# A change to a kernel

A Trainium2 kernel in raw Bass. Each change is traced through the code before it is run; then its result is given, and at the end why.

## The inputs

From the reference program:

~~~python
kernel_name = 'mk_conv_attn_hybrid_d2_conv_nhwc256_f9d7fa'
~~~

The reference program's inputs, by name, type and shape:

~~~text
x: float32 [4, 56, 56, 256]
L0_conv_Wq: float32 [256, 32]
L0_conv_bq: float32 [32]
L0_conv_Wk: float32 [256, 32]
L0_conv_bk: float32 [32]
L0_conv_Wv: float32 [256, 256]
L0_conv_bv: float32 [256]
L0_conv_rpb: float32 [8, 13, 13]
L0_conv_Wp: float32 [256, 256]
L0_conv_bp: float32 [256]
L1_attn_w_qkv: float32 [256, 768]
L1_attn_b_qkv: float32 [768]
L1_attn_w_out: float32 [256, 256]
L1_attn_b_out: float32 [256]
L1_ffn_gate_w: float32 [256, 8]
L1_ffn_gate_b: float32 [8]
L1_ffn_w1: float32 [8, 256, 1024]
L1_ffn_b1: float32 [8, 1024]
L1_ffn_w2: float32 [8, 1024, 256]
L1_ffn_b2: float32 [8, 256]
~~~

## The kernel

This version passes the check below. Parts that the changes do not touch are left out, as marked.

~~~python
from contextlib import ExitStack
import numpy as np
import concourse.bass as bass
from concourse import mybir
F32 = mybir.dt.float32
F32R = mybir.dt.float32r
U32 = mybir.dt.uint32
U8 = mybir.dt.uint8
ALU = mybir.AluOpType
ACT = mybir.ActivationFunctionType
AX_X = mybir.AxisListType.X
B, H, W, C = 4, 56, 56, 256
N = H * W
T = B * N
TT = 112
NT = N // TT
GW = 4 * TT
NG = N // GW
CC = C // 128
NH, HD, LR = 8, 32, 4
K7 = 7
RPB = 2 * K7 - 1
SUB = W // K7
HT = N // NH
TR = HT // H
QT = 29
# ... lines 27 to 31 left out
KT = (N + 127) // 128
KTAIL = N - 128 * (KT - 1)
# ... lines 34 to 39 left out
class Count:
    def __init__(self, eng, sem, base):
        self.eng, self.sem, self.base, self.n = eng, sem, base, 0
    def after(self, instruction):
        self.n += 1
        instruction.then_inc(self.sem, 1)
        self.eng.wait_ge(self.sem, self.base + self.n)
def inverse_root(dve, ch, out, variance, eps, spread, rooted, n):
    dve.tensor_scalar(out, variance, eps, None, ALU.add).then_inc(spread, 1)
    dve.wait_ge(rooted, n)
    ch.after(dve.reciprocal(out, out))
def root(act, out, spread, rooted, n):
    act.wait_ge(spread, n)
    act.activation(out, out, ACT.Sqrt).then_inc(rooted, 1)
def layer0_project(nc, A, S):
    with ExitStack() as ctx:
        def sb(name, shape, dt=F32):
            return ctx.enter_context(nc.sbuf_tensor("p0_" + name, shape, dt))
        def sem(name):
            return ctx.enter_context(nc.semaphore("p0_" + name))
        idn = sb("idn", [TT, TT])
# ... lines 61 to 63 left out
        bqk = sb("bqk", [64, 1])
        sqk = sb("sqk", [64, 1])
        bvb = sb("bvb", [TT, C])
        xs = sb("xs", [TT, NT, C])
        xT = sb("xT", [128, CC, N])
        stats = sb("stats", [128, CC, NG, 6])
        mv = sb("mv", [128, CC, 2])
# ... lines 71 to 73 left out
        rstd = sb("rstd", [128, CC])
        tmp = sb("tmp", [64, 2, GW])
        qkh = sb("qkh", [64, N], F32R)
        qkl = sb("qkl", [64, N], F32R)
        vs = sb("vs", [TT, NT, C])
        idle = sb("idle", [128, 2])
# ... lines 80 to 82 left out
        PS = ctx.enter_context(nc.psum_tensor("p0_ps", [128, 8, 512], F32))
        consts, loaded, turned, copied = sem("consts"), sem("loaded"), sem("turned"), sem("copied")
        stat, grouped, normed, chain = sem("stat"), sem("grouped"), sem("normed"), sem("chain")
        qk_made, qk_read, qk_split = sem("qk_made"), sem("qk_read"), sem("qk_split")
        v_made, v_read, stored, image_done = sem("v_made"), sem("v_read"), sem("stored"), sem("image_done")
        spread, rooted = sem("spread"), sem("rooted")
        rpb_loaded, filled, negated = sem("rpb_loaded"), sem("far_filled"), sem("rpb_negated")
        tables_filled, placed, tiled = sem("tables_filled"), sem("rows_placed"), sem("tiles_placed")
        CHAIN = 5 + NG
        block = ctx.enter_context(nc.Block())
# ... lines 93 to 178 left out
        def _(act):
            with act.Fori(0, B) as b:
                for k in range(CC * NG):
                    g, c = divmod(k, CC)
                    act.wait_ge(turned, b * (CC * NG) + k + 1)
                    act.activation(xT[:, c, GW * g:GW * g + GW], PS[:, k % 4, 0:GW], ACT.Copy).then_inc(copied, 1)
                root(act, rstd[:, :], spread, rooted, b + 1)
                act.wait_ge(image_done, b + 1)
# ... lines 187 to 228 left out
def layer0_attend(nc, A, S):
    with ExitStack() as ctx:
        def sb(name, shape, dt=F32):
            return ctx.enter_context(nc.sbuf_tensor("n0_" + name, shape, dt))
        def sem(name):
            return ctx.enter_context(nc.semaphore("n0_" + name))
        PAD = TR
        KW = 8 * W
        U = 4 * QT
        NLOAD = 16 * (16 + 16 + SUB)
        INVERT, NORM, TURN, COPY, MIX, READ = 2, 3, 4, 5, 9, 14
        NSM, NP, NPT = 4, 6, 12
        BS, BT, BO = 0, 3, 6
        idn = sb("idn", [TT, TT])
        bias = sb("bias", [TT, 4, 5, KW])
# ... lines 244 to 249 left out
        vt = sb("vt", [TT, 4 * NT, HD])
# ... lines 251 to 256 left out
        yT = sb("yT", [128, N])
        PS = ctx.enter_context(nc.psum_tensor("n0_ps", [128, 8, 512], F32))
        consts, zeroed, bias_done = sem("consts"), sem("zeroed"), sem("bias_done")
        bias_loaded = [sem("bias_loaded0"), sem("bias_loaded1")]
        loaded, queries_placed, keys_placed = sem("loaded"), sem("queries_placed"), sem("keys_placed")
        values_placed, scored, maxed = sem("values_placed"), sem("scored"), sem("maxed")
        exped, inverted, normed, turned = sem("exped"), sem("inverted"), sem("normed"), sem("turned")
        copied, mixed, out_read, stored = sem("copied"), sem("mixed"), sem("out_read"), sem("stored")
        steps = sem("steps")
        kv = [first_key_row(r) for r in range(QT)]
        block = ctx.enter_context(nc.Block())
        @block.sync
        def _(sp):
            def load(g, b, it):
# ... lines 271 to 274 left out
                for hh in range(4):
                    tok = g * (4 * HT) + hh * HT
                    for term in range(4):
                        rows = slice(32 * hh + 4 * term, 32 * hh + 4 * term + 4)
# ... lines 279 to 284 left out
                for s in range(SUB):
                    src = S["v0"][b, g * (4 * HT):(g + 1) * (4 * HT), HD * s:HD * s + HD]
# ... lines 287 to 313 left out
        def _(pe):
            pe.wait_ge(consts, 16)
            with pe.Fori(0, 2 * B) as it:
                pe.wait_ge(keys_placed, it + 1)
                pe.wait_ge(queries_placed, it + 1)
                for n in range(4 * QT + MIX):
                    if n < U:
# ... lines 321 to 323 left out
                        rows = slice(32 * hh, 32 * hh + 16)
# ... lines 325 to 354 left out
        def _(dve):
            def read_out(it, r):
# ... lines 357 to 359 left out
                t0, t1 = (7, 14) if r == 0 else (0, 7) if r == QT - 1 else (0, 14)
# ... lines 361 to 366 left out
            with dve.Fori(0, 2) as g:
# ... lines 368 to 373 left out
                dve.sem_inc(steps, 1)
                with dve.Fori(0, B) as b:
                    it = g * B + b
                    dve.wait_ge(loaded, (it + 1) * NLOAD)
                    dve.tensor_copy(qp[:, :].rearrange("p (r s t) -> p r s t", r=QT, s=SUB),
                                    qn[:, :, :].rearrange("p s (r t) -> p r s t", r=QT)).then_inc(queries_placed, 1)
                    for n in range(4 * (QT - 1) + READ + 1):
                        if n < U:
# ... lines 382 to 385 left out
                            dve.sem_inc(steps, 1)
# ... lines 387 to 390 left out
                        if NORM <= n < U + NORM:
                            m = n - NORM
                            dve.wait_ge(inverted, it * U + m + 1)
                            dve.tensor_scalar(P[:, m % NP, :], P[:, m % NP, :], rc[:, m % 8:m % 8 + 1], None,
                                              ALU.mult).then_inc(normed, 1)
                        if INVERT <= n < U + INVERT:
                            m = n - INVERT
                            dve.wait_ge(exped, it * U + m + 1)
                            dve.reciprocal(rc[:, m % 8:m % 8 + 1], rs[:, m % 8:m % 8 + 1]).then_inc(inverted, 1)
                        if n >= READ and (n - READ) % 4 == 0:
                            read_out(it, (n - READ) // 4)
        @block.scalar
        def _(act):
            with act.Fori(0, 2 * B) as it:
                act.wait_ge(loaded, (it + 1) * NLOAD)
                act.activation(vt[:, :, :], vn[:, :, :], ACT.Copy).then_inc(values_placed, 1)
                for n in range(U + COPY):
                    if n < U:
                        act.wait_ge(maxed, it * U + n + 1)
                        if n >= NP:
                            act.wait_ge(turned, it * U + n - NP + 1)
                        act.activation(P[:, n % NP, :], sm[:, n % NSM, :], ACT.Exp, bias=mx[:, n % 8:n % 8 + 1],
                                       scale=-1.0, accum_out=rs[:, n % 8:n % 8 + 1]).then_inc(exped, 1)
                    if n >= COPY:
                        m = n - COPY
                        act.wait_ge(turned, it * U + m + 1)
                        if m >= NPT and m % 4 == 0:
                            act.wait_ge(mixed, it * QT + (m - NPT) // 4 + 1)
                        act.activation(PTs[:, m % NPT, :], PS[0:TT, BT + m % 3, 0:KW], ACT.Copy).then_inc(copied, 1)
                act.wait_ge(mixed, (it + 1) * QT)
        @block.gpsimd
        def _(pool):
            with pool.Fori(0, 2 * B) as it:
                pool.wait_ge(loaded, (it + 1) * NLOAD)
                pool.sem_inc(steps, 1)
                pool.tensor_copy(kp[:, :, :], kn[:, :, :]).then_inc(keys_placed, 1)
                pool.wait_ge(scored, (it + 1) * U)
def layer0_output(nc, A, S):
    with ExitStack() as ctx:
        def sb(name, shape, dt=F32):
            return ctx.enter_context(nc.sbuf_tensor("o0_" + name, shape, dt))
# ... lines 432 to 597 stand in the diff
            return ctx.enter_context(nc.sbuf_tensor("a1_" + name, shape, dt))
        def sem(name):
            return ctx.enter_context(nc.semaphore("a1_" + name))
        QUADS = 2 * B
        STEPS = NG * KT
        MX = 4 * KT * NG
        HMX = KT * NG
        PAIRS = KT // 2
        SUMS = PAIRS + 1
        HS = 4 * STEPS
        LAG = 5
        RING, MAXES = 5, 3
        HEAD_STEPS = 42
        idn = sb("idn", [128, 128])
        ones = sb("ones", [128, HD])
        qp = sb("qp", [98, 4, N], F32R)
        kp = sb("kp", [98, 4, N], F32R)
        hq = sb("hq", [96, N], F32R)
        hk = sb("hk", [96, N], F32R)
        vt = sb("vt", [128, KT, 128])
# ... lines 618 to 622 left out
        P = sb("P", [128, 2 * RING, 2, GW])
        added2 = sb("added2", [128, 6, 2, GW])
        sums = sb("sums", [128, GW])
        y = sb("y", [128, 2, GW])
        yo = sb("yo", [128, 2, GW])
        PS = ctx.enter_context(nc.psum_tensor("a1_ps", [128, 8, 512], F32))
        MAX, MIX, SUM = 3, 6, 7
        consts, cleared, loaded, head_loaded = sem("consts"), sem("cleared"), sem("loaded"), sem("head_loaded")
        keyed, topped, chain, top_turned = sem("keyed"), sem("topped"), sem("chain"), sem("top_turned")
        neg_stored, neg_loaded = sem("neg_stored"), sem("neg_loaded")
        scored, exped, added, mixed, summed = sem("scored"), sem("exped"), sem("added"), sem("mixed"), sem("summed")
# ... lines 634 to 636 left out
        steps = sem("steps")
        CHAIN = 5
        KGROUPS = [(5 * u, min(5 * u + 5, KT)) for u in range(KT // 5)]
        LOADS = 3 * NG + 3 * len(KGROUPS) + len(KGROUPS) + 1
        def rows_of(t):
            return 128 if t < KT - 1 else KTAIL
# ... lines 643 to 652 left out
        block = ctx.enter_context(nc.Block())
        @block.sync
        def _(sp):
            def load_q(m, j):
                for term in range(3):
                    sp.dma_start(qp[32 * term:32 * term + 32, :, GW * j:GW * j + GW].bitcast(F32),
                                 S["q1"][(0, 0, 1)[term], m].rearrange("(h d) n -> d h n", d=HD)
                                 [:, :, GW * j:GW * j + GW]).then_inc(loaded, 16)
            def load_kv(m, u):
                t0, t1 = KGROUPS[u]
                c0, c1 = 128 * t0, min(128 * t1, N)
                for term in range(3):
                    sp.dma_start(kp[32 * term:32 * term + 32, :, c0:c1].bitcast(F32),
# ... lines 666 to 674 stand in the diff
                sp.dma_start(S["neg"][1], negl[:, :].bitcast(F32)).then_inc(neg_stored, 16)
                sp.wait_ge(neg_stored, (m + 1) * 32)
                sp.dma_start(qp[96:98, :, :].bitcast(F32),
                             S["neg"].rearrange("u (h t) p -> u h (t p)", h=4)[:, :, 0:N]).then_inc(neg_loaded, 16)
            def store_y(q, j):
                sp.wait_ge(divided, q * NG + j + 1)
                sp.dma_start(S["y1T"][q, :, GW * j:GW * j + GW], yo[:, j % 2, :]).then_inc(stored[j % 2], 16)
            def quad(q, more):
                m = q + 1
                for n in range(STEPS + 1):
                    if more and n in (1, HEAD_STEPS, 2 * HEAD_STEPS, 3 * HEAD_STEPS):
                        hh = n // HEAD_STEPS
                        sp.wait_ge(keyed, m * MX + HMX * hh)
                        for term in range(3):
                            rows = slice(32 * term, 32 * term + 32)
                            head = slice(HD * hh, HD * hh + HD)
                            sp.dma_start(hq[rows, :].bitcast(F32), S["q1"][(0, 0, 1)[term], m, head, :])\
                              .then_inc(head_loaded, 16)
                            sp.dma_start(hk[rows, :].bitcast(F32), S["k1"][(0, 1, 0)[term], m, head, :])\
# ... lines 694 to 705 left out
            sp.dma_start(idn[:, :], A["eye"]).then_inc(consts, 16)
# ... lines 707 to 717 left out
        def _(pe):
            def product_for_maximum(m, i, q_of, k_of):
# ... lines 720 to 724 left out
                pe.matmul(PS[0:rows_of(t), MAX + i % MAXES, 0:GW], q_of(hh)[:, 128 * t:128 * t + rows_of(t)],
                          k_of(hh)[:, GW * k:GW * k + GW], start=True, stop=True).then_inc(keyed, 1)
            def turn_maxima(m):
                pe.wait_ge(chain, m * CHAIN + 2)
                pe.transpose(PS[0:4 * KT, MAX + 1, 0:128], top[:, :], idn[:, :]).then_inc(top_turned, 1)
            def mix(q, n):
                j, t = divmod(n, KT)
                rows = rows_of(t)
# ... lines 733 to 735 left out
                if rows < 128:
                    pe.sem_inc(steps, 1)
# ... lines 738 to 741 left out
                if t == KT - 1:
# ... lines 743 to 745 left out
                    last.then_inc(summed, 1)
# ... lines 747 to 802 left out
        def _(dve):
# ... lines 804 to 862 left out
        def _(act):
# ... lines 864 to 873 left out
            def quad(q):
                for n in range(STEPS):
                    t = n % KT
                    for hh in range(4):
                        pair = hh // 2
                        if n >= RING and hh % 2 == 0:
                            j0, t0 = divmod(n - RING, KT)
# ... lines 881 to 901 left out
        def _(pool):
            with pool.Fori(0, QUADS) as q:
                for j in range(NG):
                    for u in range(PAIRS):
                        for pair in range(2):
                            n = KT * j + 2 * u
                            a = 2 * (PAIRS * j + u) + pair
                            if pair == 0 and a >= 6:
                                before = PAIRS * j + u - 3
                                pool.wait_ge(summed, q * (SUMS * NG) + sum_number(before // PAIRS, before % PAIRS))
                            pool.wait_ge(exped, q * HS + 4 * (n + 1) + 2 * pair + 2)
                            pool.tensor_tensor(added2[:, a % 6, :, :], P[:, (2 * n + pair) % (2 * RING), :, :],
                                               P[:, (2 * n + 2 + pair) % (2 * RING), :, :], ALU.add).then_inc(added, 1)
                pool.wait_ge(summed, (q + 1) * (SUMS * NG))
def layer1_output(nc, A, S):
    with ExitStack() as ctx:
        def sb(name, shape, dt=F32):
            return ctx.enter_context(nc.sbuf_tensor("o1_" + name, shape, dt))
        def sem(name):
            return ctx.enter_context(nc.semaphore("o1_" + name))
        idn = sb("idn", [TT, TT])
# ... lines 923 to 926 left out
        yT = sb("yT", [128, CC, N])
        ts = sb("ts", [TT, NT, C])
        xn = sb("xn", [TT, 4, C])
        xT = sb("xT", [128, CC, N])
        stats = sb("stats", [TT, NT, 6])
        mv = sb("mv", [TT, NT, 2])
        rstd = sb("rstd", [TT, NT])
        lg = sb("lg", [TT, NT, EXP])
        zero = sb("zero", [1, C])
        idle = sb("idle", [TT, 2])
        spread, rooted = sem("spread"), sem("rooted")
        PS = ctx.enter_context(nc.psum_tensor("o1_ps", [128, 8, 512], F32))
        consts, loaded, made, summed, normed = sem("consts"), sem("loaded"), sem("made"), sem("summed"), sem("normed")
        turned, copied, chain, gated, gate_read = sem("turned"), sem("copied"), sem("chain"), sem("gated"), sem("gate_read")
        zeroed, zero_stored, stored, image_done = sem("zeroed"), sem("zero_stored"), sem("stored"), sem("image_done")
        CHAIN = 4
        block = ctx.enter_context(nc.Block())
# ... lines 944 to 996 left out
        def _(act):
            with act.Fori(0, B) as b:
                root(act, rstd[:, :], spread, rooted, b + 1)
                for k in range(CC * NG):
                    g, c = divmod(k, CC)
                    act.wait_ge(turned, b * (CC * NG) + k + 1)
                    act.activation(xT[:, c, GW * g:GW * g + GW], PS[:, 4 + k % 4, 0:GW], ACT.Copy).then_inc(copied, 1)
                act.wait_ge(image_done, b + 1)
# ... lines 1005 to 1038 left out
def route(nc, A, S):
    with ExitStack() as ctx:
        def sb(name, shape, dt=F32):
            return ctx.enter_context(nc.sbuf_tensor("r_" + name, shape, dt))
        def sem(name):
            return ctx.enter_context(nc.semaphore("r_" + name))
        J = B * NT
# ... lines 1046 to 1061 left out
        before = sb("before", [TT, EXP, J])
        zeros = sb("zeros", [TT, J])
        token = sb("token", [TT, J])
        rows = sb("rows", [TT, J, 2])
        empty = sb("empty", [112, SLOTS // 112, 2])
        PS = ctx.enter_context(nc.psum_tensor("r_ps", [128, 4, 512], F32))
        loaded, chain, told, counted, shifted = sem("loaded"), sem("chain"), sem("told"), sem("counted"), sem("shifted")
        exped, table_cleared, scattered = sem("exped"), sem("table_cleared"), sem("scattered")
        emptied, placed = sem("emptied"), sem("placed")
        block = ctx.enter_context(nc.Block())
# ... lines 1072 to 1076 left out
        def _(sp):
            for dst, src in ((lg[:, :, :], S["logits"]), (back[:, :], A["back"]), (first[:, :], A["first"]),
                             (upper[:, :], A["upper"]), (token[:, :], A["token"])):
                sp.dma_start(dst, src).then_inc(loaded, 16)
            sp.wait_ge(emptied, 2)
            sp.dma_start(S["table"].rearrange("(p a) b -> p a b", p=112), empty[:, :, :]).then_inc(table_cleared, 16)
            sp.wait_ge(table_cleared, 16)
        @block.gpsimd
        def _(pool):
            pool.memset(empty[:, :, 0], float(T)).then_inc(emptied, 1)
            pool.memset(empty[:, :, 1], 0.0).then_inc(emptied, 1)
            pool.wait_ge(table_cleared, 16)
            pool.wait_ge(placed, 1)
            for j in range(J):
                pool.indirect_dma_start(out=S["table"], out_offset=bass.IndirectOffsetOnAxis(ap=slotu[:, j:j + 1], axis=0),
                                        in_=rows[:, j, :], in_offset=None, bounds_check=SLOTS - 1,
                                        oob_is_err=False).then_inc(scattered, 16)
            pool.wait_ge(scattered, 16 * J)
        @block.scalar
        def _(act):
            act.wait_ge(shifted, 1)
            act.activation(e2[:, :, :], e2[:, :, :], ACT.Exp).then_inc(exped, 1)
        @block.tensor
        def _(pe):
            pe.wait_ge(told, 1)
            for half in range(2):
                cols = hot[:, :, :].rearrange("p j e -> p (j e)")[:, half * HALF:half * HALF + HALF]
                pe.matmul(PS[0:TT, half, 0:HALF], upper[:, :], cols, start=True, stop=True).then_inc(counted, 1)
                pe.matmul(PS[0:TT, 2 + half, 0:HALF], ones[:, :], cols, start=True, stop=True).then_inc(counted, 1)
# ... lines 1106 to 1147 left out
def experts(nc, A, S):
    with ExitStack() as ctx:
        def sb(name, shape, dt=F32):
            return ctx.enter_context(nc.sbuf_tensor("e_" + name, shape, dt))
        def sem(name):
            return ctx.enter_context(nc.semaphore("e_" + name))
        FB = FF // 128
        ST = (CAP + 127) // 128
        STAIL = CAP - 128 * (ST - 1)
        SG = (ST + 3) // 4
        idn = sb("idn", [128, 128])
# ... lines 1159 to 1165 left out
        xn = sb("xn", [128, 4, C])
        stats = sb("stats", [128, ST, 6])
        mv = sb("mv", [128, ST, 2])
        rstd = sb("rstd", [128, ST])
        xT = sb("xT", [128, 2, CC, 512])
# ... lines 1171 to 1176 left out
        idle = sb("idle", [128, 2])
        spread, rooted = sem("spread"), sem("rooted")
        PS = ctx.enter_context(nc.psum_tensor("e_ps", [128, 8, 512], F32))
        consts, cleared, told, gathered = sem("consts"), sem("cleared"), sem("told"), sem("gathered")
        loaded = [sem("loaded0"), sem("loaded1")]
        chain, normed, turned, copied = sem("chain"), sem("normed"), sem("turned"), sem("copied")
        hidden, relued, made, finished = sem("hidden"), sem("relued"), sem("made"), sem("finished")
# ... lines 1184 to 1186 left out
        steps = sem("steps")
        CHAIN = 3 * SG + 4 * ST
# ... lines 1189 to 1192 left out
        block = ctx.enter_context(nc.Block())
# ... lines 1194 to 1200 left out
        def _(sp):
            def load(e, p):
                sp.dma_start(tab[:, p, 0:ST - 1, :],
                             S["table"][bass.ds(e * CAP, 128 * (ST - 1)), :].rearrange("(t p) b -> p t b", p=128))\
                  .then_inc(loaded[p], 16)
                sp.dma_start(tab[0:STAIL, p, ST - 1, :], S["table"][bass.ds(e * CAP + 128 * (ST - 1), STAIL), :])\
                  .then_inc(loaded[p], 16)
                sp.dma_start(w1[:, p, :, :], A["w1"][e].rearrange("(c p) n -> p c n", p=128)).then_inc(loaded[p], 16)
                sp.dma_start(w2[:, p, :, :], A["w2"][e].rearrange("(c p) n -> p c n", p=128)).then_inc(loaded[p], 16)
                sp.dma_start(b1[:, p, :], A["b1"][e].rearrange("(c p) -> p c", p=128),
                             allow_slow_non_contiguous=True).then_inc(loaded[p], 16)
                sp.dma_start(b2b[:, p, :], A["b2"][bass.ds(e, 1), :].to_broadcast([128, C])).then_inc(loaded[p], 16)
# ... lines 1213 to 1229 left out
        def _(pool):
# ... lines 1231 to 1251 left out
        def _(pe):
            def turn(e, g):
                tiles = range(4 * g, min(4 * g + 4, ST))
                pe.wait_ge(normed, e * ST + tiles[-1] + 1)
                for c in range(CC):
                    if g >= 1:
                        pe.wait_ge(copied, e * (CC * SG) + (g - 1) * CC + c + 1)
                    for t in tiles:
                        last = pe.transpose(PS[:, c, 128 * (t % 4):128 * (t % 4) + size(t)],
                                            xn[0:size(t), t % 4, 128 * c:128 * c + 128],
                                            idn[0:size(t), 0:size(t)])
                    last.then_inc(turned, 1)
# ... lines 1264 to 1291 left out
        def _(act):
            def expert(i, p, more):
                e = 2 * i + p
                act.wait_ge(loaded[p], (i + 1) * 96)
                for g in range(SG):
                    root(act, rstd[:, 4 * g:min(4 * g + 4, ST)], spread, rooted, e * SG + g + 1)
                    for c in range(CC):
                        act.wait_ge(turned, e * (CC * SG) + g * CC + c + 1)
                        act.activation(xT[:, g % 2, c, 0:width(g)], PS[:, c, 0:width(g)], ACT.Copy).then_inc(copied, 1)
                    if g >= 1:
                        act.wait_ge(made, e * ST + 4 * g)
                    for f in range(FB):
                        n = g * FB + f
                        act.wait_ge(hidden, e * (SG * FB) + n + 1)
                        act.activation(hT[:, f, 0:width(g)], PS[:, 2 + n % 3, 0:width(g)], ACT.Relu,
                                       bias=b1[:, p, f:f + 1]).then_inc(relued, 1)
                act.wait_ge(made, (e + 1) * ST)
            for_experts(act, expert)
        @block.vector
        def _(dve):
# ... lines 1312 to 1314 left out
            dve.memset(tab[:, :, ST - 1, :], float(T)).then_inc(cleared, 1)
            dve.sem_inc(read, 2)
            def tell(i, p):
                dve.wait_ge(loaded[p], (i + 1) * 96)
                dve.tensor_copy(tok[:, p, :], tab[:, p, :, 0]).then_inc(told, 1)
            def expert(i, p, more):
                e = 2 * i + p
                ch = Count(dve, chain, e * CHAIN)
                def finish(t):
                    s = size(t)
                    y_, f_, n_, o_ = (v[0:s, t % 2, :] for v in (y, fin, nan, yf))
                    dve.wait_ge(made, e * ST + t + 1)
                    dve.tensor_tensor(y_, PS[0:s, 5 + t % 2, 0:C], b2b[0:s, p, :], ALU.add).then_inc(read, 1)
# ... lines 1328 to 1340 left out
                    dve.tensor_tensor(o_, o_, xg[0:s, p, t, :], ALU.add).then_inc(finished, 1)
                for g in range(SG):
                    tiles = range(4 * g, min(4 * g + 4, ST))
                    for t in tiles:
# ... lines 1345 to 1347 left out
                        last = dve.bn_stats(stats[0:s, t, :], xg[0:s, p, t, :])
                    ch.after(last)
                    dve.tensor_copy(idle[:, 1:2], idle[:, 0:1])
                    for t in tiles:
                        last = dve.bn_aggr(mv[0:size(t), t, :], stats[0:size(t), t, :])
                    ch.after(last)
                    inverse_root(dve, ch, rstd[:, 4 * g:tiles[-1] + 1], mv[:, 4 * g:tiles[-1] + 1, 1], 1e-5,
                                 spread, rooted, e * SG + g + 1)
                    for t in tiles:
                        s = size(t)
                        if g >= 1:
                            dve.wait_ge(turned, e * (CC * SG) + g * CC)
                        dve.tensor_scalar(xn[0:s, t % 4, :], xg[0:s, p, t, :], mv[0:s, t, 0:1], rstd[0:s, t:t + 1],
                                          ALU.subtract, ALU.mult).then_inc(normed, 1)
# ... lines 1362 to 1364 left out
                        for t in range(4 * g - 4, 4 * g):
                            finish(t)
                for t in range(4 * SG - 4, ST):
                    finish(t)
                assert ch.n == CHAIN, ch.n
            tell(0, 0)
            for_experts(dve, expert)
STAGES = (layer0_project, layer0_attend, layer0_output, layer1_attend, layer1_output, route, experts)
SCRATCH = {
    "toeplitz": [W, NH * RPB, W],
    "bias": [NH, 5, TT, 8 * W],
    "qk0": [B, 2, 64, N],
    "v0": [B, N, C],
    "y0T": [2 * B, 128, N],
# ... lines 1379 to 1385 stand in the diff
    "logits": [TT, B * NT, EXP],
    "table": [SLOTS, 2],
}
INPUTS = {
    "x": "x", "L0_conv_Wq": "Wq0", "L0_conv_bq": "bq0", "L0_conv_Wk": "Wk0", "L0_conv_bk": "bk0",
    "L0_conv_Wv": "Wv0", "L0_conv_bv": "bv0", "L0_conv_rpb": "rpb", "L0_conv_Wp": "Wp0", "L0_conv_bp": "bp0",
    "L1_attn_w_qkv": "w_qkv", "L1_attn_b_qkv": "b_qkv", "L1_attn_w_out": "w_out", "L1_attn_b_out": "b_out",
    "L1_ffn_gate_w": "gate_w", "L1_ffn_gate_b": "gate_b", "L1_ffn_w1": "w1", "L1_ffn_b1": "b1",
    "L1_ffn_w2": "w2", "L1_ffn_b2": "b2",
}
def shape_constants():
    one = np.ones((128, 1), np.float32)
    group = C // 32
    return {
        "eye": np.eye(128, dtype=np.float32),
        "group_mean": np.kron(np.eye(128 // group, dtype=np.float32), np.full((group, group), 1.0 / group, np.float32)),
# ... lines 1402 to 1405 left out
        "token": np.arange(T, dtype=np.float32).reshape(B * NT, TT).T.copy(),
    }
def build(nc, A, S):
    A = dict(A)
# ... lines 1410 to 1414 left out
def kernel(**inputs):
# ... lines 1416 to 1418 left out
    arrays, A = {}, {}
# ... lines 1420 to 1422 left out
        A[short] = nc.dram_tensor("in_" + short, a.shape, mybir.dt.from_np(a.dtype), kind="ExternalInput").ap()
    A["out"] = nc.dram_tensor("result", (B, H, W, C), F32, kind="ExternalOutput").ap()
    S = {n: nc.dram_tensor("scratch_" + n, s, F32, kind="Internal").ap() for n, s in SCRATCH.items()}
# ... lines 1426 to 1428 left out
~~~

## The check

Each version is built for the chip and then run in the instruction-level simulator with its race detector on. The run must end, and the outputs must be finite and agree with the reference within bounds. A version can fail by a data race, a semaphore race, a deadlock, NaN or inf, wrong values, a read of memory that it has not written, or a refusal by the build. The simulator fills memory that was never written with NaN and refuses most reads of bytes that still belong to an earlier tile.

## Change 1, to the kernel above

~~~diff
--- before.py
+++ after.py
@@ -432,166 +432,241 @@
         def sem(name):
             return ctx.enter_context(nc.semaphore("o0_" + name))
         QB = 4
+        G = B * NG
+        RL, RT, RS = 4, 4, 3
         idn = sb("idn", [TT, TT])
         wp = sb("wp", [128, CC, C])
         wqkv = sb("wqkv", [128, CC, 3 * C])
         bqk = sb("bqk", [128, QB])
         bpb = sb("bpb", [TT, C])
-        bvb = sb("bvb", [128, C])
-        yT = sb("yT", [128, CC, N])
-        ts = sb("ts", [TT, NT, C])
-        xn = sb("xn", [TT, 4, C])
-        xT = sb("xT", [128, CC, N])
-        stats = sb("stats", [TT, NT, 6])
-        mv = sb("mv", [TT, NT, 2])
-        rstd = sb("rstd", [TT, NT])
-        tmp = sb("tmp", [128, 2, GW])
-        high = sb("high", [128, 2, N], F32R)
-        low = sb("low", [128, 2, N], F32R)
-        vs = sb("vs", [128, KT, C])
+        bvb = sb("bvb", [TT, C])
+        yT = sb("yT", [128, RL, CC, GW])
+        ts = sb("ts", [TT, RT, 4, C])
+        xn = sb("xn", [TT, 2, 4, C])
+        xT = sb("xT", [128, 2, CC, GW])
+        stats = sb("stats", [TT, 2, 4, 6])
+        mv = sb("mv", [TT, 2, 4, 2])
+        rstd = sb("rstd", [TT, 2, 4])
+        high = sb("high", [128, RS, QB, GW], F32R)
+        low = sb("low", [128, RS, QB, GW], F32R)
+        vs = sb("vs", [TT, RS, 4, C])
         idle = sb("idle", [TT, 2])
+        PS = ctx.enter_context(nc.psum_tensor("o0_ps", [128, 8, 512], F32))
+        PROJ, TURN, QK, VAL = 0, 2, 4, 6
+        consts, shifted, scaled = sem("consts"), sem("shifted"), sem("scaled")
+        loaded = [sem("loaded%d" % k) for k in range(RL)]
+        t_stored = [sem("t_stored%d" % k) for k in range(RT)]
+        qk_stored = [sem("qk_stored%d" % k) for k in range(RS)]
+        v_stored = [sem("v_stored%d" % k) for k in range(RS)]
+        biased, made, summed, normed = sem("biased"), sem("made"), sem("summed"), sem("normed")
+        turned, copied, chain = sem("turned"), sem("copied"), sem("chain")
         spread, rooted = sem("spread"), sem("rooted")
-        steps = sem("steps")
-        PS = ctx.enter_context(nc.psum_tensor("o0_ps", [128, 8, 512], F32))
-        consts, loaded, made, summed, normed = sem("consts"), sem("loaded"), sem("made"), sem("summed"), sem("normed")
-        turned, copied, chain = sem("turned"), sem("copied"), sem("chain")
-        qk_made, qk_read, qk_split = sem("qk_made"), sem("qk_read"), sem("qk_split")
+        qk_made, qk_high, qk_split = sem("qk_made"), sem("qk_high"), sem("qk_split")
         v_made, v_read = sem("v_made"), sem("v_read")
-        part_stored = [sem("part_stored0"), sem("part_stored1")]
-        v_stored, t_stored, image_done = sem("v_stored"), sem("t_stored"), sem("image_done")
-        CHAIN = 4 + QB * NG
         block = ctx.enter_context(nc.Block())
         @block.sync
         def _(sp):
+            def load(k):
+                b, g = divmod(k, NG)
+                if k >= RL:
+                    sp.wait_ge(made, 4 * (k - RL) + 4)
+                    sp.wait_ge(t_stored[k % RT], 16 * (k // RT))
+                    sp.wait_ge(normed, 4 * (k - RT) + 4)
+                at = slice(GW * g, GW * g + GW)
+                sp.dma_start(yT[:, k % RL, :, :], S["y0T"][2 * b:2 * b + 2, :, at].rearrange("c p n -> p c n"))\
+                  .then_inc(loaded[k % RL], 16)
+                sp.dma_start(ts[:, k % RT, :, :], A["x"][b, at, :].rearrange("(j p) c -> p j c", p=TT))\
+                  .then_inc(loaded[k % RL], 16)
+            def store_t(k):
+                b, g = divmod(k, NG)
+                sp.wait_ge(summed, 4 * k + 4)
+                sp.dma_start(S["t0"][b, GW * g:GW * g + GW, :].rearrange("(j p) c -> p j c", p=TT), ts[:, k % RT, :, :])\
+                  .then_inc(t_stored[k % RT], 16)
+            def store_qkv(k):
+                b, g = divmod(k, NG)
+                at = slice(GW * g, GW * g + GW)
+                for q in range(QB):
+                    sp.wait_ge(qk_split, QB * k + q + 1)
+                    for part, src in ((0, high), (1, low)):
+                        sp.dma_start(S["q1" if q < 2 else "k1"][part, b * 2 + q % 2, :, at],
+                                     src[:, k % RS, q, :].bitcast(F32)).then_inc(qk_stored[k % RS], 16)
+                sp.wait_ge(v_read, 4 * k + 4)
+                for g2 in range(2):
+                    sp.dma_start(S["v1"][b * 2 + g2, at, :].rearrange("(j p) d -> p j d", p=TT),
+                                 vs[:, k % RS, :, 128 * g2:128 * g2 + 128]).then_inc(v_stored[k % RS], 16)
+            for dst, src in ((idn[:, :], A["eye"][0:TT, 0:TT]),
+                             (wp[:, :, :], A["Wp0"].rearrange("(c p) n -> p c n", p=128)),
+                             (bpb[:, :], A["bp0"].rearrange("(a n) -> a n", a=1).to_broadcast([TT, C]))):
+                sp.dma_start(dst, src).then_inc(consts, 16)
+            load(0)
+            sp.dma_start(wqkv[:, :, :], A["w_qkv"].rearrange("(c p) n -> p c n", p=128)).then_inc(consts, 16)
             sp.dma_start(bqk[:, :], A["b_qkv"][0:2 * C].rearrange("(q p) -> p q", p=128),
                          allow_slow_non_contiguous=True).then_inc(consts, 16)
-            for dst, src in ((idn[:, :], A["eye"][0:TT, 0:TT]),
-                             (wp[:, :, :], A["Wp0"].rearrange("(c p) n -> p c n", p=128)),
-                             (wqkv[:, :, :], A["w_qkv"].rearrange("(c p) n -> p c n", p=128)),
-                             (bpb[:, :], A["bp0"].rearrange("(a n) -> a n", a=1).to_broadcast([TT, C])),
-                             (bvb[:, :], A["b_qkv"][2 * C:3 * C].rearrange("(a n) -> a n", a=1).to_broadcast([128, C]))):
-                sp.dma_start(dst, src).then_inc(consts, 16)
-            with sp.Fori(0, B) as b:
-                sp.dma_start(yT[:, :, :], S["y0T"][bass.ds(b * 2, 2)].rearrange("c p n -> p c n")).then_inc(loaded, 16)
-                sp.dma_start(ts[:, :, :], A["x"][b].rearrange("(j p) c -> p j c", p=TT)).then_inc(loaded, 16)
-                sp.wait_ge(summed, (b + 1) * NT)
-                sp.dma_start(S["t0"][b].rearrange("(j p) c -> p j c", p=TT), ts[:, :, :]).then_inc(t_stored, 16)
-                for q in range(QB):
-                    sp.wait_ge(qk_split, b * (QB * NG) + (q + 1) * NG)
-                    sp.sem_inc(steps, 1)
-                    for part, src in ((0, high), (1, low)):
-                        sp.dma_start(S["q1" if q < 2 else "k1"][part, b * 2 + q % 2],
-                                     src[:, q % 2, :].bitcast(F32)).then_inc(part_stored[q % 2], 16)
-                sp.wait_ge(v_read, (b + 1) * KT)
-                sp.sem_inc(steps, 1)
-                for g in range(2):
-                    sp.dma_start(S["v1"][b * 2 + g, :, 0:KT - 1, :], vs[:, 0:KT - 1, 128 * g:128 * g + 128])\
-                      .then_inc(v_stored, 16)
-                    sp.dma_start(S["v1"][b * 2 + g, 0:KTAIL, KT - 1, :],
-                                 vs[0:KTAIL, KT - 1, 128 * g:128 * g + 128]).then_inc(v_stored, 16)
-                for w in range(2):
-                    sp.wait_ge(part_stored[w], (b + 1) * (QB * 16))
-                    sp.sem_inc(steps, 1)
-                sp.wait_ge(v_stored, (b + 1) * 64)
-                sp.sem_inc(steps, 1)
-                sp.wait_ge(t_stored, (b + 1) * 16)
-                sp.sem_inc(image_done, 1)
+            sp.dma_start(bvb[:, :], A["b_qkv"][2 * C:3 * C].rearrange("(a n) -> a n", a=1).to_broadcast([TT, C]))\
+              .then_inc(consts, 16)
+            load(1)
+            load(2)
+            for k in range(G + 1):
+                if k + 3 < G:
+                    load(k + 3)
+                if k < G:
+                    store_t(k)
+                if k >= 1:
+                    store_qkv(k - 1)
+            for k in range(RT):
+                sp.wait_ge(t_stored[k], 16 * len(range(k, G, RT)))
+            for k in range(RS):
+                sp.wait_ge(qk_stored[k], 16 * 2 * QB * len(range(k, G, RS)))
+                sp.wait_ge(v_stored[k], 32 * len(range(k, G, RS)))
+        @block.gpsimd
+        def _(pool):
+            pool.wait_ge(consts, 96)
+            pool.tensor_scalar(bqk[:, 0:2], bqk[:, 0:2], float(C) ** -0.5, None, ALU.mult).then_inc(shifted, 1)
+            for c in range(CC):
+                pool.tensor_scalar(wqkv[:, c, 0:C], wqkv[:, c, 0:C], float(C) ** -0.5, None, ALU.mult).then_inc(scaled, 1)
+            for k in range(G):
+                pool.wait_ge(loaded[k % RL], 32 * (k // RL + 1))
+                for u in range(4):
+                    pool.tensor_tensor(ts[:, k % RT, u, :], ts[:, k % RT, u, :], bpb[:, :], ALU.add).then_inc(biased, 1)
         @block.tensor
         def _(pe):
-            pe.wait_ge(consts, 96)
-            with pe.Fori(0, B) as b:
-                pe.wait_ge(loaded, (b + 1) * 32)
-                for j in range(NT):
-                    if j >= 4:
-                        pe.wait_ge(summed, b * NT + j - 3)
+            def project(k):
+                pe.wait_ge(loaded[k % RL], 32 * (k // RL + 1))
+                for u in range(4):
+                    n = 4 * k + u
+                    if n >= 4:
+                        pe.wait_ge(summed, n - 3)
                     for c in range(CC):
-                        last = pe.matmul(PS[0:TT, j % 4, 0:C], yT[:, c, TT * j:TT * j + TT], wp[:, c, :],
+                        last = pe.matmul(PS[0:TT, PROJ + u // 2, C * (u % 2):C * (u % 2) + C],
+                                         yT[:, k % RL, c, TT * u:TT * u + TT], wp[:, c, :],
                                          start=(c == 0), stop=(c == CC - 1))
                     last.then_inc(made, 1)
-                for g in range(NG):
-                    pe.wait_ge(normed, b * NT + 4 * g + 4)
-                    if g >= 2:
-                        pe.wait_ge(copied, b * (CC * NG) + 2 * g - 2)
+            def turn(k):
+                pe.wait_ge(normed, 4 * k + 4)
+                for c in range(CC):
+                    if k >= 1:
+                        pe.wait_ge(copied, CC * (k - 1) + c + 1)
+                    for u in range(4):
+                        last = pe.transpose(PS[:, TURN + c, TT * u:TT * u + TT], xn[:, k % 2, u, 128 * c:128 * c + 128],
+                                            idn[:, :])
+                    last.then_inc(turned, 1)
+            def queries_and_keys(k):
+                pe.wait_ge(copied, CC * k + CC)
+                for q in range(QB):
+                    n = QB * k + q
+                    if n >= 2:
+                        pe.wait_ge(qk_split, n - 1)
                     for c in range(CC):
-                        for u in range(4):
-                            last = pe.transpose(PS[:, 4 + (2 * g + c) % 4, TT * u:TT * u + TT],
-                                                xn[:, u, 128 * c:128 * c + 128], idn[:, :])
-                        last.then_inc(turned, 1)
-                pe.wait_ge(copied, (b + 1) * (CC * NG))
-                for n in range(QB * NG):
-                    q, g = divmod(n, NG)
+                        last = pe.matmul(PS[:, QK + n % 2, 0:GW], wqkv[:, c, 128 * q:128 * q + 128],
+                                         xT[:, k % 2, c, :], start=(c == 0), stop=(c == CC - 1))
+                    last.then_inc(qk_made, 1)
+            def values(k):
+                for u in range(4):
+                    n = 4 * k + u
                     if n >= 4:
-                        pe.wait_ge(qk_read, b * (QB * NG) + n - 3)
+                        pe.wait_ge(v_read, n - 3)
                     for c in range(CC):
-                        last = pe.matmul(PS[:, n % 4, 0:GW], wqkv[:, c, 128 * q:128 * q + 128],
-                                         xT[:, c, GW * g:GW * g + GW], start=(c == 0), stop=(c == CC - 1))
-                    last.then_inc(qk_made, 1)
-                for j in range(KT):
-                    rows = 128 if j < KT - 1 else KTAIL
-                    if j >= 4:
-                        pe.wait_ge(v_read, b * KT + j - 3)
-                    for c in range(CC):
-                        last = pe.matmul(PS[0:rows, 4 + j % 4, 0:C], xT[:, c, 128 * j:128 * j + rows],
-                                         wqkv[:, c, 2 * C:3 * C], start=(c == 0), stop=(c == CC - 1))
+                        last = pe.matmul(PS[0:TT, VAL + u // 2, C * (u % 2):C * (u % 2) + C],
+                                         xT[:, k % 2, c, TT * u:TT * u + TT], wqkv[:, c, 2 * C:3 * C],
+                                         start=(c == 0), stop=(c == CC - 1))
                     last.then_inc(v_made, 1)
-                pe.wait_ge(image_done, b + 1)
+            pe.wait_ge(consts, 96)
+            project(0)
+            pe.wait_ge(scaled, CC)
+            for k in range(G):
+                turn(k)
+                if k + 1 < G:
+                    project(k + 1)
+                queries_and_keys(k)
+                values(k)
         @block.scalar
         def _(act):
-            with act.Fori(0, B) as b:
-                root(act, rstd[:, :], spread, rooted, b + 1)
-                for k in range(CC * NG):
-                    g, c = divmod(k, CC)
-                    act.wait_ge(turned, b * (CC * NG) + k + 1)
-                    act.activation(xT[:, c, GW * g:GW * g + GW], PS[:, 4 + k % 4, 0:GW], ACT.Copy).then_inc(copied, 1)
-                act.wait_ge(image_done, b + 1)
+            def take_turned(k):
+                for c in range(CC):
+                    act.wait_ge(turned, CC * k + c + 1)
+                    if k >= 2 and c == 0:
+                        act.wait_ge(v_made, 4 * (k - 2) + 4)
+                    act.activation(xT[:, k % 2, c, :], PS[:, TURN + c, 0:GW], ACT.Copy).then_inc(copied, 1)
+            def high_of(k, q):
+                n = QB * k + q
+                if k >= RS and q == 0:
+                    act.wait_ge(qk_stored[k % RS], 16 * 2 * QB * (k // RS))
+                act.wait_ge(qk_made, n + 1)
+                act.activation(high[:, k % RS, q, :], PS[:, QK + n % 2, 0:GW], ACT.Identity, bias=bqk[:, q:q + 1])\
+                   .then_inc(qk_high, 1)
+            act.wait_ge(shifted, 1)
+            root(act, rstd[:, 0, :], spread, rooted, 1)
+            for k in range(G):
+                take_turned(k)
+                high_of(k, 0)
+                high_of(k, 1)
+                if k + 1 < G:
+                    root(act, rstd[:, (k + 1) % 2, :], spread, rooted, k + 2)
+                high_of(k, 2)
+                high_of(k, 3)
         @block.vector
         def _(dve):
+            ch = Count(dve, chain, 0)
+            def add_up(k):
+                if k == 0:
+                    dve.wait_ge(consts, 96)
+                for u in range(4):
+                    n = 4 * k + u
+                    dve.wait_ge(biased, n + 1)
+                    dve.wait_ge(made, n + 1)
+                    t = ts[:, k % RT, u, :]
+                    dve.tensor_tensor(t, PS[0:TT, PROJ + u // 2, C * (u % 2):C * (u % 2) + C], t, ALU.add).then_inc(summed, 1)
+                    if u >= 1:
+                        dve.wait_ge(summed, n)
+                        dve.bn_stats(stats[:, k % 2, u - 1, :], ts[:, k % RT, u - 1, :])
+            def spreads(k):
+                dve.wait_ge(summed, 4 * k + 4)
+                ch.after(dve.bn_stats(stats[:, k % 2, 3, :], ts[:, k % RT, 3, :]))
+                dve.tensor_copy(idle[:, 1:2], idle[:, 0:1])
+                for u in range(4):
+                    last = dve.bn_aggr(mv[:, k % 2, u, :], stats[:, k % 2, u, :])
+                ch.after(last)
+                dve.tensor_scalar(rstd[:, k % 2, :], mv[:, k % 2, :, 1], 1e-5, None, ALU.add).then_inc(spread, 1)
+            def normalise(k):
+                dve.wait_ge(rooted, k + 1)
+                ch.after(dve.reciprocal(rstd[:, k % 2, :], rstd[:, k % 2, :]))
+                if k >= 2:
+                    dve.wait_ge(turned, CC * (k - 2) + CC)
+                for u in range(4):
+                    dve.tensor_scalar(xn[:, k % 2, u, :], ts[:, k % RT, u, :], mv[:, k % 2, u, 0:1],
+                                      rstd[:, k % 2, u:u + 1], ALU.subtract, ALU.mult).then_inc(normed, 1)
+            def low_of(k, q):
+                n = QB * k + q
+                if k >= RS and q == 0:
+                    dve.wait_ge(qk_stored[k % RS], 16 * 2 * QB * (k // RS))
+                dve.wait_ge(qk_high, n + 1)
+                dve.scalar_tensor_tensor(low[:, k % RS, q, :], PS[:, QK + n % 2, 0:GW], bqk[:, q:q + 1],
+                                         high[:, k % RS, q, :].bitcast(F32), ALU.add, ALU.subtract).then_inc(qk_split, 1)
+            def value(k, u):
+                n = 4 * k + u
+                if k >= RS and u == 0:
+                    dve.wait_ge(v_stored[k % RS], 32 * (k // RS))
+                dve.wait_ge(v_made, n + 1)
+                dve.tensor_tensor(vs[:, k % RS, u, :], PS[0:TT, VAL + u // 2, C * (u % 2):C * (u % 2) + C], bvb[:, :],
+                                  ALU.add).then_inc(v_read, 1)
             dve.memset(idle[:, :], 0.0)
-            dve.wait_ge(consts, 96)
-            with dve.Fori(0, B) as b:
-                ch = Count(dve, chain, b * CHAIN)
-                dve.wait_ge(loaded, (b + 1) * 32)
-                for j in range(NT):
-                    last = dve.tensor_tensor(ts[:, j, :], ts[:, j, :], bpb[:, :], ALU.add)
-                ch.after(last)
-                for j in range(NT):
-                    dve.wait_ge(made, b * NT + j + 1)
-                    dve.tensor_tensor(ts[:, j, :], PS[0:TT, j % 4, 0:C], ts[:, j, :], ALU.add).then_inc(summed, 1)
-                    if j >= 1:
-                        dve.wait_ge(summed, b * NT + j)
-                        dve.bn_stats(stats[:, j - 1, :], ts[:, j - 1, :])
-                dve.wait_ge(summed, (b + 1) * NT)
-                ch.after(dve.bn_stats(stats[:, NT - 1, :], ts[:, NT - 1, :]))
-                dve.tensor_copy(idle[:, 1:2], idle[:, 0:1])
-                for j in range(NT):
-                    last = dve.bn_aggr(mv[:, j, :], stats[:, j, :])
-                ch.after(last)
-                inverse_root(dve, ch, rstd[:, :], mv[:, :, 1], 1e-5, spread, rooted, b + 1)
-                for j in range(NT):
-                    if j >= 4:
-                        dve.wait_ge(turned, b * (CC * NG) + 2 * (j // 4))
-                    dve.tensor_scalar(xn[:, j % 4, :], ts[:, j, :], mv[:, j, 0:1], rstd[:, j:j + 1],
-                                      ALU.subtract, ALU.mult).then_inc(normed, 1)
-                for n in range(QB * NG):
-                    q, g = divmod(n, NG)
-                    dve.wait_ge(qk_made, b * (QB * NG) + n + 1)
-                    t = tmp[:, n % 2, :]
-                    dve.tensor_scalar(t, PS[:, n % 4, 0:GW], bqk[:, q:q + 1], float(C) ** -0.5 if q < 2 else 1.0,
-                                      ALU.add, ALU.mult).then_inc(qk_read, 1)
-                    if q >= 2 and g == 0:
-                        dve.wait_ge(part_stored[q % 2], b * (QB * 16) + 32)
-                    dve.wait_ge(qk_read, b * (QB * NG) + n + 1)
-                    at = slice(GW * g, GW * g + GW)
-                    ch.after(dve.tensor_copy(high[:, q % 2, at], t))
-                    dve.tensor_tensor(low[:, q % 2, at], t, high[:, q % 2, at].bitcast(F32), ALU.subtract)\
-                       .then_inc(qk_split, 1)
-                for j in range(KT):
-                    rows = 128 if j < KT - 1 else KTAIL
-                    dve.wait_ge(v_made, b * KT + j + 1)
-                    dve.tensor_tensor(vs[0:rows, j, :], PS[0:rows, 4 + j % 4, 0:C], bvb[0:rows, :], ALU.add)\
-                       .then_inc(v_read, 1)
-                assert ch.n == CHAIN
-                dve.wait_ge(image_done, b + 1)
+            add_up(0)
+            spreads(0)
+            normalise(0)
+            dve.wait_ge(shifted, 1)
+            for k in range(G):
+                if k + 1 < G:
+                    add_up(k + 1)
+                low_of(k, 0)
+                if k + 1 < G:
+                    spreads(k + 1)
+                low_of(k, 1)
+                low_of(k, 2)
+                if k + 1 < G:
+                    normalise(k + 1)
+                low_of(k, 3)
+                for u in range(4):
+                    value(k, u)
 def layer1_attend(nc, A, S):
     with ExitStack() as ctx:
         def sb(name, shape, dt=F32):
@@ -666,9 +741,9 @@
                                  S["k1"][(0, 1, 0)[term], m].rearrange("(h d) n -> d h n", d=HD)[:, :, c0:c1])\
                       .then_inc(loaded, 16)
                 full = min(t1, KT - 1)
-                sp.dma_start(vt[:, t0:full, :], S["v1"][m, :, t0:full, :]).then_inc(loaded, 16)
+                sp.dma_start(vt[:, t0:full, :], S["v1"][m, 128 * t0:128 * full, :].rearrange("(t p) d -> p t d", p=128)).then_inc(loaded, 16)
                 if t1 == KT:
-                    sp.dma_start(vt[0:KTAIL, KT - 1, :], S["v1"][m, 0:KTAIL, KT - 1, :]).then_inc(loaded, 16)
+                    sp.dma_start(vt[0:KTAIL, KT - 1, :], S["v1"][m, 128 * (KT - 1):N, :]).then_inc(loaded, 16)
             def move_neg(m):
                 sp.wait_ge(chain, (m + 1) * CHAIN)
                 sp.dma_start(S["neg"][0], negh[:, :].bitcast(F32)).then_inc(neg_stored, 16)
@@ -1379,7 +1454,7 @@
     "t0": [B, N, C],
     "q1": [2, 2 * B, 128, N],
     "k1": [2, 2 * B, 128, N],
-    "v1": [2 * B, 128, KT, 128],
+    "v1": [2 * B, N, 128],
     "neg": [2, 4 * KT, 128],
     "y1T": [2 * B, 128, N],
     "t1": [T + 1, C],
~~~

### Trace

**1. The diff, hunk by hunk.**
- Hunk 1, buffers of `layer0_output`: whole-image tiles become rings. `yT` and `ts` have 4 slots, `xn`, `xT`, `stats`, `mv` and `rstd` have 2, and `high`, `low` and `vs` have 3. G = B·NG = 28 groups of GW = 448 tokens.
- Hunk 1, PSUM: PROJ is banks 0-1, TURN 2-3, QK 4-5, VAL 6-7. PROJ and VAL put two 256-column outputs into each bank.
- Hunk 1, engines: loops are unrolled. GpSimd scales `wqkv` and `bqk` and adds `bpb`. ScalarE makes `high`, VectorE makes `low`.
- Hunk 2: `layer1_attend` loads `vt` from a row-major `v1`.
- Hunk 3: the shape of `v1` becomes `[2*B, N, 128]`.

**2. Constants.** Six DMAs increment `consts`: idn, wp, bpb, wqkv, bqk, bvb. That gives 96, which PE, GpSimd and VectorE all wait for. GpSimd then scales `bqk[:, 0:2]` (`shifted` 1) and both chunks of `wqkv` (`scaled` 2). PE runs `project(0)`, which reads only `wp`, and then waits for `scaled` 2. ScalarE and VectorE wait for `shifted` 1 before using `bqk`. The factor 1/16 now applies to both the query weight and its bias, matching (x+b)/16.

**3. Input ring.** Are `yT` and `ts` reloaded too early? For k = 4, `load` waits for `made` 4, `t_stored[0]` 16 and `normed` 4. For k = 27 these are `made` 96, `t_stored[3]` 16·6 = 96 and `normed` 96, and six stores of slot 3 (k = 3..23) precede it. `made` covers PE's reads, `t_stored` the store, `normed` the last VectorE read. Each `loaded[k]` gets 32 per trip, and the next trip starts only after both waiters passed, because `made` and `summed` depend on them. No two trips mix in the count.

**4. Transpose and projection inputs.** `xn[:, k % 2]` is rewritten at k = 2 after `turned` 2, so group 0 has been transposed. `xT[:, 0]` is rewritten at k = 2 after `v_made` 4, and PE finishes matmuls in order, so queries, keys and values of group 0 are done. TURN bank 2 at k = 1 waits for `copied` 1, bank 3 for `copied` 2. The two chunks use separate banks.

**5. Queries and keys.** PE at n = 2 waits for `qk_split` 1 before overwriting bank 4. ScalarE reads that bank first (`qk_high`), and VectorE reads it only after `dve.wait_ge(qk_high, n + 1)`. All three accesses to one bank are in sequence. `low_of` has one PSUM tensor, one SBUF tensor and a pointer scalar, which is legal. (PS + bias) − high gives the remainder intended.

**6. Output rings.** `high[0]` at k = 3 waits for `qk_stored[0]` 128, and group 0 issues 8 DMAs of 16. `vs[0]` waits for `v_stored[0]` 32 from two DMAs. At the end slots hold 10, 9 and 9 groups, and the final waits use the same lengths.

**7. Deadlock?** VectorE at k = 0 enters `add_up(1)`, needing `made` 5..8. PE reaches `project(1)` after `turn(0)`, which needs only `normed` 4. `low_of(0, 0)` needs `qk_high` 1, which ScalarE gives after `take_turned(0)`. `spreads(1)` precedes `low_of(0, 1)`, and ScalarE's root for k = 1 waits for `spread` 2 after `high_of(0, 1)`. `normalise(1)` then gets `rooted` 2. PE's n = 2 needs `qk_split` 1 and n = 3 needs 2; both arrive. Sync issues `load(k+3)` using only group k−1, and `store_qkv(k-1)` at trip k, before group k+2 needs its slot. No cycle appears, and the last trip skips the k+1 parts on every engine.

**8. Statistics.** `bn_stats` of u−1 waits for `summed` n, so its row is complete. `bn_aggr` follows a `chain` wait and an idle copy. The add of eps follows another `chain` wait. Per group `chain` rises by 3, and only VectorE increments it.

**9. `v1`.** Stores put token 448g + 112j + p at its own row. Loads take rows 128·t0 to 128·full; for the last group that is 2560 to 3072 (four tiles), and the tail 3072 to 3136 holds 64 rows = KTAIL. The shape agrees. Final waits on sync cover the stores.

**10. Do the shared PROJ and VAL banks keep engines apart?** `PS[0:TT, VAL + u // 2, C * (u % 2):...]` puts u = 0 at bytes 0-1023 of bank 6 and u = 1 at bytes 1024-2047 of the same bank, partitions 0-111. The later `start=True` clears written bits, but the first group is complete, so values survive.

Timing is another matter. PE finishes n = 0 and raises `v_made` to 1. VectorE's `value(0, 0)` waits only for `v_made` 1 and then reads bank 6. PE, with no wait for n < 4, writes u = 1 into bank 6. Nothing orders that write against the read. For k = 1, n = 4 waits for `v_read` 1, so PE may write the first half of bank 6 while VectorE reads n = 1 from its second half.

PROJ repeats this: in `project(1)`, n = 4 raises `made` 5, VectorE reads bank 0, and n = 5 needs only `summed` 2, already met. The old code gave each output its own bank (`j % 4`, `4 + j % 4`). The Trainium skill's PSUM page says a TensorE write and a VectorE read in one bank and quadrant collide even at disjoint columns, and that guarding must go by bank.

**11. Space.** The largest new tiles are `high` and `low`, 21504 bytes each per partition; the rest together is well below the limit.

**12. Weighing.** Semaphore counts, ring reuse, layout and arithmetic close. What stays open is step 10: PE writes and VectorE reads of banks 0, 1, 6 and 7 have no order, and tight waits make overlap likely in nearly every group. The bytes are disjoint, so a detector that looks only at byte overlap would let it pass, which leaves real doubt. The forecast is a PSUM bank conflict, first met in `project`/`add_up` or `values`/`value`.

Verdict before the run: it fails with a data race (chance of passing: 42 in 100).

### Result

The version failed with a data race.

~~~text
PsumBankConflict: PSUM bank conflict (core 0): DVE READ(o0_ps) and the earlier PE WRITE(o0_ps) both use PSUM bank 0, partitions 0-31, and nothing orders them: the earlier instruction is PE instruction #8868 and engine DVE is only synchronized with PE instructions through #8866.
Prior Instruction I-6116 :  PE Matmult out=[dt.float32@o0_ps_set+256:[[4096, 112], [1, 256]]] in=[dt.float32@o0_wp_set+256:[[512, 128], [1, 256]], dt.float32@o0_yT_set+560:[[3584, 128], [1, 112]]] start_tensor_calc=False stop_tensor_calc=True tile_size=(128, 128) tile_position=(0, 0)  update:S[o0_made]++1
Current Instruction I-7925 : DVE TensorTensor wait:S[o0_made]>=1 out=[dt.float32@o0_ts_set:[[4096, 112], [1, 256]]] in=[dt.float32@o0_ps_set:[[4096, 112], [1, 256]], dt.float32@o0_ts_set:[[4096, 112], [1, 256]]] op=AluOpType.add  update:S[o0_summed]++1
~~~

## Trying a fix

Step 10 found this. In bank 0, the DVE read after `made` 1 is ordered only through PE #8866, while #8868 is output 1's second matmul: `o0_ps_set+256` is u = 1, and `o0_yT_set+560` is 448 + 112. VAL needs the same cure: alternate banks, each reused after its read.

~~~diff
--- before.py
+++ after.py
@@ -535,8 +535,8 @@
                 for u in range(4):
                     n = 4 * k + u
-                    if n >= 4:
-                        pe.wait_ge(summed, n - 3)
+                    if n >= 2:
+                        pe.wait_ge(summed, n - 1)
                     for c in range(CC):
-                        last = pe.matmul(PS[0:TT, PROJ + u // 2, C * (u % 2):C * (u % 2) + C],
+                        last = pe.matmul(PS[0:TT, PROJ + n % 2, 0:C],
                                          yT[:, k % RL, c, TT * u:TT * u + TT], wp[:, c, :],
                                          start=(c == 0), stop=(c == CC - 1))
@@ -564,8 +564,8 @@
                 for u in range(4):
                     n = 4 * k + u
-                    if n >= 4:
-                        pe.wait_ge(v_read, n - 3)
+                    if n >= 2:
+                        pe.wait_ge(v_read, n - 1)
                     for c in range(CC):
-                        last = pe.matmul(PS[0:TT, VAL + u // 2, C * (u % 2):C * (u % 2) + C],
+                        last = pe.matmul(PS[0:TT, VAL + n % 2, 0:C],
                                          xT[:, k % 2, c, TT * u:TT * u + TT], wqkv[:, c, 2 * C:3 * C],
                                          start=(c == 0), stop=(c == CC - 1))
@@ -616,5 +616,5 @@
                     dve.wait_ge(made, n + 1)
                     t = ts[:, k % RT, u, :]
-                    dve.tensor_tensor(t, PS[0:TT, PROJ + u // 2, C * (u % 2):C * (u % 2) + C], t, ALU.add).then_inc(summed, 1)
+                    dve.tensor_tensor(t, PS[0:TT, PROJ + n % 2, 0:C], t, ALU.add).then_inc(summed, 1)
                     if u >= 1:
                         dve.wait_ge(summed, n)
@@ -648,5 +648,5 @@
                     dve.wait_ge(v_stored[k % RS], 32 * (k // RS))
                 dve.wait_ge(v_made, n + 1)
-                dve.tensor_tensor(vs[:, k % RS, u, :], PS[0:TT, VAL + u // 2, C * (u % 2):C * (u % 2) + C], bvb[:, :],
+                dve.tensor_tensor(vs[:, k % RS, u, :], PS[0:TT, VAL + n % 2, 0:C], bvb[:, :],
                                   ALU.add).then_inc(v_read, 1)
             dve.memset(idle[:, :], 0.0)
~~~

Output n now shares its bank only with n - 2, and `summed` or `v_read` n - 1 proves that output read before PE writes again. The tighter waits could deadlock, but `add_up(k + 1)` consumes `project(k + 1)` before later PE work is needed, and `value(k, u)` follows reads that `values(k)` never delays. No space or count changes. TURN and QK already wait per bank. A fault hidden behind the early stop remains the main risk. Chance of passing: 85 in 100.

The patched version passed the check.

The run confirms that alternating banks together with the waits for n - 1 cures the fault; the patched version was not run on a chip. PROJ and VAL were patched together, so neither hunk is proven alone. The forecast's "Output n now shares its bank only with n - 2" is false: `n % 2` puts all outputs of one parity there, and n - 2 is the latest. Given up: two outputs per bank, and a PE lead of four outputs, now two.

## Why change 1 failed

TensorE and VectorE must be guarded by bank and quadrant, not by address, says the Trainium skill's PSUM page. It measured `PSUM_COLLISION` with wrong read data even at disjoint columns, so a chip would be harmed too whenever the two overlap in time (not run). Before the change four outputs in flight had four banks, `PS[0:TT, j % 4, 0:C]`, and `summed` j - 3 freed the bank being refilled.

The trace in hindsight. The trace's forecast was right, and step 10 decided it. Recounted and holding: 96 for `consts`, 28 groups, waits of 96 at k = 27, 128 and 32 for the output rings, 10, 9 and 9 groups per slot, 21504 bytes. Step 10 illustrated PROJ with `project(1)`, but the reported pair already falls in `project(0)`. Its VAL example for k = 1 is false: before n = 4 of `values(1)`, PE has waited in `queries_and_keys(1)` for `qk_split` 6, which `low_of(1, 1)` raises after every `value(0, u)`, so that write cannot meet the read of n = 1. The unordered VAL pairs lie within one group, as in step 10's example for `value(0, 0)`. The result settles step 12's doubt: for a PE write and a DVE read in PSUM, as here, the detector goes by bank and partitions, not by byte overlap. The message does not name the VAL sharing that step 10 also found; the patched version no longer has it.

To carry over. When a change packs two matmul outputs into one PSUM bank, check that each write into the bank and each read of it by another engine in the same quadrant are ordered one way or the other, even where the columns are disjoint.
